# A change to a kernel

A Trainium2 kernel in raw Bass. Each change is traced through the code before it is run; then its result is given, and at the end why.

## The inputs

The reference program's inputs, by name, type and shape:

~~~text
x: float32 [64, 128, 128]
ctx_1024: float32 [64, 77, 128]
fside_BxSxS2_0: float32 [64, 128, 77]
mask_BxSxS2_ff0: float32 [64, 128, 77]
L0_attn_w_qkv: float32 [384, 128]
L0_attn_w_swiglu: float32 [256, 128]
L0_attn_w_out: float32 [128, 128]
L0_xattn_Wq: float32 [128, 128]
L0_xattn_bq: float32 [128]
L0_xattn_Wk: float32 [128, 128]
L0_xattn_bk: float32 [128]
L0_xattn_Wv: float32 [128, 128]
L0_xattn_bv: float32 [128]
L0_xattn_Wo: float32 [128, 128]
L0_xattn_bo: float32 [128]
L0_ffn_router_w: float32 [8, 128]
L0_ffn_expert_bias: float32 [8]
L0_ffn_w1: float32 [8, 256, 128]
L0_ffn_w3: float32 [8, 256, 128]
L0_ffn_w2: float32 [8, 128, 256]
L0_ffn_sw1: float32 [2, 256, 128]
L0_ffn_sw3: float32 [2, 256, 128]
L0_ffn_sw2: float32 [2, 128, 256]
L1_attn_W_in: float32 [128, 512]
L1_attn_b_in: float32 [512]
L1_attn_conv_w: float32 [256, 1, 4]
L1_attn_conv_b: float32 [256]
L1_attn_x_proj_w: float32 [256, 48]
L1_attn_dt_proj_w: float32 [16, 256]
L1_attn_dt_bias: float32 [256]
L1_attn_A_log: float32 [256, 16]
L1_attn_D_param: float32 [256]
L1_attn_W_out: float32 [256, 128]
L1_attn_b_out: float32 [128]
L1_xattn_Wq: float32 [128, 1024]
L1_xattn_bq: float32 [1024]
L1_xattn_Wk: float32 [128, 1024]
L1_xattn_bk: float32 [1024]
L1_xattn_Wv: float32 [128, 1024]
L1_xattn_bv: float32 [1024]
L1_xattn_Wo: float32 [1024, 128]
L1_xattn_bo: float32 [128]
L1_xattn_ln_gamma: float32 [128]
L1_xattn_ln_beta: float32 [128]
L1_ffn_w_gate: float32 [512, 128]
L1_ffn_w_up: float32 [512, 128]
L1_ffn_w_down: float32 [128, 512]
~~~

## The kernel

This version passes the check below. Parts that the changes do not touch are left out, as marked.

~~~python
from contextlib import ExitStack
import numpy as np
import concourse.bass as bass
from concourse import mybir
F32 = mybir.dt.float32
BF16 = mybir.dt.bfloat16
U32 = mybir.dt.uint32
ALU = mybir.AluOpType
ACT = mybir.ActivationFunctionType
AX = mybir.AxisListType
ds = bass.ds
B, T, D = 64, 128, 128
S2 = 77
GB = 4
NG = B // GB
# ... lines 16 to 28 left out
        self.sem = sem
        self.per_pass = per_pass
    def at(self, done, k):
        return done * self.per_pass + k
def behind(i, n):
    return not isinstance(i, int) or i >= n
def clear_spent(core, sp):
# ... lines 36 to 41 stand in the diff
        self.own, self.own_ctx = [], ExitStack()
    def sb(self, name, shape, dt=F32):
        return self.ctx.enter_context(self.nc.sbuf_tensor(name, shape, dt))
# ... lines 45 to 50 left out
    def sig(self, name, per_pass=1):
        self.own.append(Signal(self.own_ctx.enter_context(self.nc.semaphore(name)), per_pass))
        return self.own[-1]
# ... lines 54 to 111 left out
def phase_aft(core):
    nc = core.nc
    x = core.x
    with ExitStack() as ctx:
        def sb(name, shape, dt=F32):
            return ctx.enter_context(nc.sbuf_tensor(name, shape, dt))
# ... lines 118 to 120 left out
        def sig(name, per_pass=1):
            return core.sig(name, per_pass)
# ... lines 123 to 143 left out
        u_ps = ps("a_u_ps", [128, GT])
        g_ps = ps("a_g_ps", [128, GT])
        o_ps = v_ps
# ... lines 147 to 151 left out
        x_normed = sig("a_x_normed")
# ... lines 153 to 179 left out
        def on(g):
            return 0 <= g < NG
# ... lines 182 to 203 left out
        def _(pool):
# ... lines 205 to 211 left out
            def normalise(g):
                pool.wait_ge(x_rms.sem, x_rms.at(g, 1))
                if g >= 1:
                    pool.wait_ge(x_turned.sem, x_turned.at(g - 1, 1))
                nc.gpsimd.tensor_tensor(xn[:, :, :], x[:, g * GB:(g + 1) * GB, :],
                                        x_ms[:, :].unsqueeze(2).broadcast_to([128, GB, 128]),
                                        ALU.mult).then_inc(x_normed.sem, 1)
# ... lines 219 to 232 left out
            def step(g):
                if on(g + 4):
                    x_rms_of(g + 4)
                    normalise(g + 4)
                if on(g + 2):
                    k_rms_of(g + 2)
                    q_rms_of(g + 2)
# ... lines 240 to 242 left out
        def _(act):
            def square_x(g):
# ... lines 245 to 250 left out
                for j in range(GB):
                    last = nc.scalar.activation(square[:, 0, j, :], x[:, g * GB + j, :], ACT.Square,
                                                scale=D ** -0.5, accum_out=x_ms[:, j:j + 1])
# ... lines 254 to 259 left out
            def square_k(g):
                act.wait_ge(k_ready.sem, k_ready.at(g, 1))
                for j in range(GB):
                    last = nc.scalar.activation(square[:, 1, j, :], k_ps[:, j, :], ACT.Square,
                                                scale=D ** -0.5, accum_out=k_ms[:, j:j + 1])
# ... lines 265 to 366 left out
            def step(g):
                if on(g + 1):
                    weigh(g + 1)
                if on(g - 1):
                    hidden(g - 1)
                if on(g + 1):
                    mean_y(g + 1)
                if on(g - 1):
                    add_up(g - 1)
# ... lines 376 to 380 left out
            def turn_x(g):
                pe.wait_ge(x_normed.sem, x_normed.at(g, 1))
                if g >= 1:
                    pe.wait_ge(xnT_ready.sem, xnT_ready.at(g - 1, 1))
                if g >= 3:
                    pe.wait_ge(yT_ready.sem, yT_ready.at(g - 3, 1))
                for j in range(GB):
                    last = nc.tensor.transpose(turn_ps[:, j * 128:(j + 1) * 128], xn[:, j, :], core.ident[:, :])
                last.then_inc(x_turned.sem, 1)
# ... lines 390 to 476 left out
        def sb(name, shape, dt=F32):
            return ctx.enter_context(nc.sbuf_tensor(name, shape, dt))
# ... lines 479 to 481 left out
        def sig(name, per_pass=1):
            return core.sig(name, per_pass)
        shift = sb("b_shift", [128, B])
# ... lines 485 to 487 left out
        xs = sb("b_xs", [128, slots, 128])
# ... lines 489 to 497 left out
        s_ps = ps("b_s_ps", [128, quads, 512])
# ... lines 499 to 501 left out
        xT_ps, q_ps, k_ps = in_ps[:, 384:512], in_ps[:, 0:128], in_ps[:, 128:128 + S2]
# ... lines 503 to 508 left out
        x_normed = sig("b_x_normed")
# ... lines 510 to 528 left out
        x_steps = sig("b_x_steps", 2)
        def on(i, k):
            return not isinstance(i, int) or 0 <= i + k < B
        def around(eng, step):
            for i in range(-6, B + 1):
                step(i, i % slots)
# ... lines 535 to 576 left out
            def step(i, s):
                if on(i, 3):
                    lower(i + 3, (s + 3) % slots)
                if on(i, 2):
                    divide(i + 2, (s + 2) % slots)
                if on(i, 5):
                    add_side(i + 5, s)
                    add_bo(i + 5, s)
# ... lines 585 to 698 left out
            def turn_x(i, s):
                pe.wait_ge(x_normed.sem, x_normed.at(i, 1))
                if behind(i, 1):
                    pe.wait_ge(v_ready.sem, v_ready.at(i - 1, 1))
                nc.tensor.transpose(xT_ps, xs[:, s, :], core.ident[:, :]).then_inc(x_turned.sem, 1)
# ... lines 704 to 779 left out
        core.y_dram = nc.dram_tensor("m_y_scratch", [2 * B * T, D], F32, kind="Internal").ap()
# ... lines 781 to 788 left out
        def sb(name, shape, dt=F32):
            return ctx.enter_context(nc.sbuf_tensor(name, shape, dt))
# ... lines 791 to 793 left out
        def sig(name, per_pass=1):
            return core.sig(name, per_pass)
        ones = sb("m_ones", [128, 128])
        which = sb("m_which", [128, top_k, GB * routed])
        shift = sb("m_shift", [128, B])
        xs = sb("m_xs", [128, slots, top_k, GB, ROW])
# ... lines 800 to 816 left out
        silu = sb("m_silu", [128, 2, GT])
        h = sb("m_h", [128, 2, shared_units, GT])
        count = sb("m_count", [128, routed])
# ... lines 820 to 827 left out
        g_ps = ps("m_g_ps", [128, 2, GT])
        u_ps = ps("m_u_ps", [128, 2, GT])
        o_ps = ps("m_o_ps", [128, 2, GT])
# ... lines 831 to 836 left out
        shifted = sig("m_shifted", 2)
        x_normed = sig("m_x_normed")
# ... lines 839 to 850 left out
        silu_ready = sig("m_silu_ready", shared_units)
# ... lines 852 to 900 left out
            def normalise(g):
                if g >= slots:
                    act.wait_ge(left.sem, left.at(g - slots, 1))
                    all_scattered(act, g - slots)
                for j in range(GB):
                    i = g * GB + j
                    last = nc.scalar.activation(xs[:, g % slots, 0, j, 0:D], x[:, i, :], ACT.Identity,
                                                bias=shift[:, i:i + 1], scale=core.rstd[:, i:i + 1])
                last.then_inc(x_normed.sem, 1)
# ... lines 910 to 1025 left out
                def step(n):
                    dve.wait_ge(table_steps.sem, table_steps.at(0, n))
# ... lines 1028 to 1080 left out
            def turn_x(g):
                pe.wait_ge(x_normed.sem, x_normed.at(g, 1))
                if g >= 1:
                    pe.wait_ge(xT_ready.sem, xT_ready.at(g - 1, 1))
                for j in range(GB):
                    last = nc.tensor.transpose(turn_ps[:, j * 128:(j + 1) * 128], xs[:, g % slots, 0, j, 0:D],
                                               core.ident[:, :])
                last.then_inc(x_turned.sem, 1)
# ... lines 1089 to 1148 left out
        def sb(name, shape, dt=F32):
            return ctx.enter_context(nc.sbuf_tensor(name, shape, dt))
# ... lines 1151 to 1153 left out
        def sig(name, per_pass=1):
            return core.sig(name, per_pass)
# ... lines 1156 to 1158 left out
        silu = sb("e_silu", [128, halves, GT])
# ... lines 1160 to 1162 left out
        g_ps = ps("e_g_ps", [128, halves, GT])
        u_ps = ps("e_u_ps", [128, halves, GT])
        o_ps = ps("e_o_ps", [128, 2, GT])
# ... lines 1166 to 1171 left out
        silu_ready = sig("e_silu_ready", halves)
# ... lines 1173 to 1261 left out
            def turn_x(t):
                landed(pe, x_in, t)
                if t >= 1:
                    pe.wait_ge(xT_ready.sem, xT_ready.at(t - 1, 1))
                for j in range(GB):
                    last = nc.tensor.transpose(turn_ps[:, j * 128:(j + 1) * 128], xg[:, t % x_slots, j, 0:D],
                                               core.ident[:, :])
                last.then_inc(x_turned.sem, 1)
# ... lines 1270 to 1316 left out
        def sb(name, shape, dt=F32):
            return ctx.enter_context(nc.sbuf_tensor(name, shape, dt))
# ... lines 1319 to 1321 left out
        def sig(name, per_pass=1):
            return core.sig(name, per_pass)
# ... lines 1324 to 1329 left out
        shift = sb("s_shift", [128, B])
        xs = sb("s_xs", [128, GB, 128])
# ... lines 1332 to 1375 left out
        x_normed = sig("s_x_normed")
# ... lines 1377 to 1408 left out
        x_steps = sig("s_x_steps")
        def ahead(g, n):
            return not isinstance(g, int) or g + n < NG
        def around(eng, body):
            for g in range(NG):
                body(g, g % 2)
# ... lines 1415 to 1420 left out
        core.vp_dram = nc.dram_tensor("c_vp_scratch", [B * S2, 16 * 128], F32, kind="Internal").ap()
        lot_in = [sig(f"s_lot_in{n}", 16) for n in range(lot_slots)]
        core.lot_out = [sig(f"s_lot_out{n}", 16) for n in range(stages)]
# ... lines 1424 to 2181 left out
def phase_cross1(core):
# ... lines 2183 to 2191 left out
    with ExitStack() as ctx:
        def sb(name, shape, dt=F32):
            return ctx.enter_context(nc.sbuf_tensor(name, shape, dt))
        def ps(name, shape, dt=F32):
            return ctx.enter_context(nc.psum_tensor(name, shape, dt))
        core.next_signals()
        def sig(name, per_pass=1):
            return core.sig(name, per_pass)
        ctxT = sb("c_ctxT", [128, 2, GB * S2])
        xs = sb("c_xs", [128, 2, 128])
# ... lines 2202 to 2210 left out
        inner = sb("c_inner", [128, 2, 128])
        inner_stats = sb("c_inner_stats", [128, 6])
# ... lines 2213 to 2218 stand in the diff
        turn_ps = ps("c_turn_ps", [128, 2, 512])
# ... lines 2220 to 2225 stand in the diff
        kept = sig("c_kept")
# ... lines 2227 to 2240 left out
        scaled = sig("c_scaled", 2)
# ... lines 2242 to 2246 left out
        def on(i):
            return 0 <= i < B
# ... lines 2249 to 2270 left out
        def _(sp):
# ... lines 2272 to 2279 left out
            def load_values(i):
# ... lines 2281 to 2287 left out
                whole = 128 * (lumps - 1)
# ... lines 2289 to 2292 left out
            def step(i):
                if (i + ahead_k + 3) % GB == 0 and on(i + ahead_k + 3):
                    load_group((i + ahead_k + 3) // GB)
                if on(i + ahead_v):
                    load_values(i + ahead_v)
# ... lines 2298 to 2305 left out
        def _(pool):
            def keep(i):
                pool.wait_ge(x_normed.sem, x_normed.at(i, 1))
                nc.gpsimd.tensor_tensor(x[:, i, :], xs[:, i % 2, :], core.w["c_bo"][:, :],
                                        ALU.add).then_inc(kept.sem, 1)
# ... lines 2311 to 2333 left out
            def first_root(g):
# ... lines 2335 to 2340 left out
                nc.gpsimd.tensor_tensor(variance, variance, core.minus_half[:, own], ALU.pow).then_inc(first_rstd.sem, 1)
# ... lines 2342 to 2352 left out
                    inner_root(i)
# ... lines 2354 to 2359 stand in the diff
            def take_x(i):
# ... lines 2361 to 2363 left out
                nc.scalar.activation(xT[:, i % xT_slots, :], f_ps[:, x_no[i] % 2, 0:128],
                                     ACT.Copy, bias=1.0).then_inc(front_taken.sem, 1)
            def take_key(u, n):
# ... lines 2367 to 2371 left out
                nc.scalar.activation(k[:, g % 2, h, :], f_ps[:, mine % 2, 0:GB * S2], ACT.Identity,
                                     bias=core.key_bias[:, h:h + 1]).then_inc(front_taken.sem, 1)
# ... lines 2374 to 2379 left out
            def exp(i):
                act.wait_ge(lowered.sem, lowered.at(i, 1))
                nc.scalar.activation(p[:, i % p_slots, :, :], p[:, i % p_slots, :, :], ACT.Exp,
                                     scale=dk ** -0.5).then_inc(exped.sem, 1)
# ... lines 2384 to 2410 left out
        def _(dve):
# ... lines 2412 to 2420 left out
            def normalise(i):
                dve.wait_ge(first_rstd.sem, first_rstd.at(i // GB, 1))
                if i >= 2:
                    dve.wait_ge(kept.sem, kept.at(i - 2, 1))
                    dve.wait_ge(front_ready.sem, front_ready.at(x_no[i - 2], 1))
                nc.vector.tensor_scalar(xs[:, i % 2, :], x[:, i, :], first_mv[:, i, 0:1], first_mv[:, i, 1:2],
                                        ALU.subtract, ALU.mult).then_inc(x_normed.sem, 1)
# ... lines 2428 to 2439 left out
            def sums(i):
# ... lines 2441 to 2443 left out
                nc.vector.tensor_reduce(norm[:, i % 2, :], p[:, i % p_slots, :, :],
                                        AX.X, ALU.add).then_inc(norm_steps.sem, 1)
                dve.wait_ge(norm_steps.sem, norm_steps.at(i, 1))
                nc.vector.reciprocal(norm[:, i % 2, :], norm[:, i % 2, :]).then_inc(norm_steps.sem, 1)
            def inner_sum(i):
                dve.wait_ge(y_ready.sem, y_ready.at(i, 1))
                dve.wait_ge(kept.sem, kept.at(i, 1))
                if i >= 2:
                    dve.wait_ge(summed.sem, summed.at(i - 2, 1))
                nc.vector.tensor_tensor(inner[:, i % 2, :], y_ps, x[:, i, :], ALU.add).then_inc(inner_steps.sem, 1)
                dve.wait_ge(inner_steps.sem, inner_steps.at(i, 1))
                nc.vector.bn_stats(inner_stats[:, :], inner[:, i % 2, :]).then_inc(inner_steps.sem, 1)
# ... lines 2456 to 2458 left out
            def inner_norm(i):
                dve.wait_ge(inner_rstd.sem, inner_rstd.at(i, 1))
# ... lines 2461 to 2466 stand in the diff
            def step(i):
# ... lines 2468 to 2475 left out
                if on(i + ahead_x):
                    normalise(i + ahead_x)
# ... lines 2478 to 2481 left out
                if on(i - 2):
# ... lines 2483 to 2488 stand in the diff
            first_fold(1)
            over_steps(step)
            dve.wait_ge(measured.sem, measured.at(B - 1, 1))
            finish_statistics(core, dve, "c")
        @block.tensor
        def _(pe):
# ... lines 2495 to 2497 left out
            def turn_x(i):
                pe.wait_ge(x_normed.sem, x_normed.at(i, 1))
                follow(x_no[i])
                nc.tensor.transpose(f_ps[:, x_no[i] % 2, 0:128], xs[:, i % 2, :],
                                    core.ident[:, :]).then_inc(front_ready.sem, 1)
# ... lines 2503 to 2509 left out
            def make(units):
                for kind, what in units:
                    if kind == "key":
                        make_key(*what)
                    else:
                        turn_x(what)
            def score(i):
                g, e = i // GB, i % GB
                pe.wait_ge(front_taken.sem, front_taken.at(max(key_no[(g * GB + GB - 1, 3)], x_no[i]), 1))
                if i >= 1:
                    pe.wait_ge(lowered.sem, lowered.at(i - 1, 1))
                for r in range(banks):
                    last = nc.tensor.matmul(scores[:, r, :, :], xT[:, i % xT_slots, :],
                                            k[:, g % 2, per * r:per * (r + 1), S2 * e:S2 * (e + 1)],
                                            start=True, stop=True)
# ... lines 2525 to 2547 left out
            def step(i):
# ... lines 2549 to 2557 left out
                make(middle)
# ... lines 2559 to 2572 stand in the diff
        def sb(name, shape, dt=F32):
            return ctx.enter_context(nc.sbuf_tensor(name, shape, dt))
        def ps(name, shape, dt=F32):
            return ctx.enter_context(nc.psum_tensor(name, shape, dt))
# ... lines 2577 to 2597 stand in the diff
        h_scale = sb("q_h_scale", [128, 2, 2])
        h_back = sb("q_h_back", [128, 2, 2])
        hq = sb("q_hq", [128, 2, inner], BF16)
        hqT = sb("q_hqT", [128, 2, inner], BF16)
        stats = sb("q_stats", [128, GB, 6])
        mean = sb("q_mean", [128, GB])
# ... lines 2604 to 2622 stand in the diff
        xq_ready = sig("q_xq_ready")
        x_turned = sig("q_x_turned")
        xT_ready = sig("q_xT_ready")
        gu_ready = sig("q_gu_ready", 2)
        silu_ready = sig("q_silu_ready", 2)
        produced = sig("q_produced", 2)
# ... lines 2629 to 2633 left out
        o_ready = sig("q_o_ready", 2)
# ... lines 2635 to 2653 stand in the diff
        def _(sp):
            for g in range(NG):
                sp.wait_ge(result_ready.sem, result_ready.at(g, 1))
                sp.dma_start(core.out[ds(g * GB, GB), :, :].rearrange("b t d -> t b d"),
                             result[:, :, :]).then_inc(stored.sem, 16)
# ... lines 2659 to 2740 stand in the diff
                if s == 0 and e == 0:
                    act.wait_ge(back_ready.sem, back_ready.at(g, 1))
# ... lines 2743 to 2749 stand in the diff
                                     scale=h_scale[:, s, e:e + 1]).then_inc(rescaled.sem, 1)
            def copy_h(k, e):
                act.wait_ge(h_turned.sem, h_turned.at(k, e + 1))
                if behind(k, 1):
                    act.wait_ge(o_ready.sem, o_ready.at(k - 1, e + 1))
                nc.scalar.activation(hqT[:, e, :], hT_ps[e], ACT.Copy).then_inc(hT_ready.sem, 1)
            def step(g):
                for s in range(2):
                    k = 2 * g + s
                    for e in range(2):
                        if on(k, 1):
# ... lines 2761 to 2829 stand in the diff
                                        apply_absolute_value=True).then_inc(h_steps.sem, 1)
            def whole_h(k, s, e):
# ... lines 2832 to 2838 stand in the diff
                nc.vector.tensor_scalar(h_top[:, s, :], h_top[:, s, :], 1e-5, 1.0 / 127.0, ALU.max,
                                        ALU.mult).then_inc(h_steps.sem, 1)
                dve.wait_ge(h_steps.sem, h_steps.at(k, 3))
                nc.vector.reciprocal(h_scale[:, s, :], h_top[:, s, :]).then_inc(h_steps.sem, 1)
            def back_h(k, s):
# ... lines 2844 to 2846 left out
                nc.vector.tensor_tensor(h_back[:, s, :], h_top[:, s, :], w_mean[:, 2:3].broadcast_to([128, 2]),
                                        ALU.mult).then_inc(h_steps.sem, 1)
# ... lines 2849 to 2855 stand in the diff
                                                   ALU.mult, ALU.add).then_inc(added.sem, 1)
                if behind(g, 1):
                    dve.wait_ge(fin_steps.sem, fin_steps.at(g - 1, 1))
                for e in range(2):
                    dve.wait_ge(added.sem, added.at(k, e + 1))
                    dve.sem_inc(stat_begun.sem, 1)
                    last = nc.vector.bn_stats(stats[:, 2 * s + e, :],
                                              x[:, ds(g * GB + 2 * s + e, 1), :].rearrange("p a d -> p (a d)"))
                last.then_inc(stat_ready.sem, 1)
            def step(g):
                for s in range(2):
# ... lines 2867 to 2894 stand in the diff
                    pe.wait_ge(xT_ready.sem, xT_ready.at(g - 1, 1))
                for j in range(GB):
                    last = nc.tensor.transpose(xT_ps[:, 128 * j:128 * (j + 1)], xq[:, j, :], ident16[:, :])
                last.then_inc(x_turned.sem, 1)
            def up(k, g, s, e):
                pe.wait_ge(xT_ready.sem, xT_ready.at(g, 1))
# ... lines 2901 to 2908 stand in the diff
                if behind(k, 1):
                    pe.wait_ge(hT_ready.sem, hT_ready.at(k - 1, e + 1))
                for b in range(inner_blocks):
                    cols = slice(128 * b, 128 * (b + 1))
                    last = nc.tensor.transpose(hT_ps[e][:, cols], hq[:, e, cols], ident16[:, :])
                last.then_inc(h_turned.sem, 1)
            def down(k, e):
# ... lines 2916 to 2918 left out
                for b in range(inner_blocks):
                    cols = slice(128 * b, 128 * (b + 1))
                    last = nc.tensor.matmul(o_ps[:, 128 * e:128 * (e + 1)], hqT[:, e, cols], ternary[:, 2, cols],
                                            start=(b == 0), stop=(b == inner_blocks - 1))
                last.then_inc(o_ready.sem, 1)
# ... lines 2924 to 2936 stand in the diff
            around(pe, step)
def build(nc, ins, out):
    with ExitStack() as ctx:
        core = Core(nc, ctx, ins, out)
        core.x = core.sb("x", [128, B, 128])
        core.stats = core.sb("stats", [128, B, 6])
        core.mean = core.sb("mean", [128, B])
        core.rstd = core.sb("rstd", [128, B])
        core.stat_gap = core.sb("stat_gap", [128, B])
        core.stat_root = core.sb("stat_root", [128, B])
        core.stat_turn = core.sb("stat_turn", [128, B])
        core.minus_half = core.sb("minus_half", [128, B])
        core.euler = core.sb("euler", [128, 32])
        core.ln_eps = core.sb("ln_eps", [128, 1])
        core.neg_rate = core.sb("neg_rate", [128, 2, 16])
        core.rms_eps = core.sb("rms_eps", [128, 2 * GB])
        core.key_bias = core.sb("key_bias", [128, 16])
        core.folded = ctx.enter_context(nc.semaphore("folded"))
        core.rooted = ctx.enter_context(nc.semaphore("rooted"))
        core.rows_dram = nc.dram_tensor("m_rows_scratch", [FILLS * 128 * FILL_ROWS, ROW], F32, kind="Internal").ap()
        core.filled = Landed(ctx.enter_context(nc.semaphore("filled")), FILLS)
        core.x_early = [Landed(ctx.enter_context(nc.semaphore(f"x_early{g}")), 1) for g in range(EARLY)]
        core.w = {}
        core.landed = {phase: Landed(ctx.enter_context(nc.semaphore(f"weights_{phase}")), len(names))
                       for phase, names in WEIGHTS.items()}
        def place(phases, within):
            for phase in phases:
                for name in WEIGHTS[phase]:
                    keep = ctx if name == "ident" else within
                    core.w[name] = keep.enter_context(nc.sbuf_tensor(f"w_{name}", list(ins[name].shape), F32))
        place("sc", ctx)
        with ExitStack() as layer0:
            place("abm", layer0)
            core.fill = layer0.enter_context(nc.sbuf_tensor("fill", [128, FILL_ROWS, ROW], F32))
            core.ident, core.upper = core.w["ident"], core.w["upper"]
# ... lines 2972 to 2974 left out
# ... lines 2975 to 2980 stand in the diff
        core.own_ctx.close()
class Landed:
    def __init__(self, sem, count):
        self.sem = sem
        self.value = 16 * count
# ... lines 2986 to 3076 left out
~~~

## The check

Each version is built for the chip and then run in the instruction-level simulator with its race detector on. The run must end, and the outputs must be finite and agree with the reference within bounds. A version can fail by a data race, a semaphore race, a deadlock, NaN or inf, wrong values, a read of memory that it has not written, or a refusal by the build. The simulator fills memory that was never written with NaN and refuses most reads of bytes that still belong to an earlier tile.

## Change 1, to the kernel above

~~~diff
--- before.py
+++ after.py
@@ -36,6 +36,7 @@
     for signal in core.spent:
         sp.sem_clear(signal.sem)
 class Core:
+    to_whole = 1.5 * 2.0 ** 23
     def __init__(self, nc, ctx, ins, out):
         self.nc, self.ctx, self.ins, self.out = nc, ctx, ins, out
         self.spent, self.spent_ctx = [], ExitStack()
@@ -2213,6 +2214,10 @@
         inner_mv = sb("c_inner_mv", [128, 2, 2])
         spare = sb("c_spare", [128, 1])
         first_mv = sb("c_first_mv", [128, B, 2])
+        ones = sb("c_ones", [128, 128])
+        w_sum = sb("c_w_sum", [128, 3])
+        w_scale = sb("c_w_scale", [128, 3])
+        ternary_of = [core.w[name] for name in ("q_wg", "q_wu", "q_wd")]
         vp_dram, lot_out = core.vp_dram, core.lot_out
         units = -(-B * S2 // 128) * heads * 128 // 512
         s_ps = ps("c_s_ps", [128, banks, 512])
@@ -2220,6 +2225,10 @@
         f_ps = ps("c_f_ps", [128, 2, 512])
         y_ps = turn_ps[:, 1, 0:128]
         scores = s_ps[:, :, 0:per * S2].rearrange("p r (j s) -> p r j s", s=S2)
+        sum_ps = s_ps[:, 0, 384:387]
+        ones_ready = sig("c_ones_ready")
+        prep_steps = sig("c_prep_steps", 8)
+        sum_ready = sig("c_sum_ready")
         loaded = sig("c_loaded", 16)
         vp_in = [sig(f"c_vp_in{n}", 32) for n in range(vp_slots)]
         x_normed = sig("c_x_normed")
@@ -2354,6 +2363,8 @@
             first_root(0)
             first_root(1)
             nc.gpsimd.tensor_tensor(beta_less_bo[:, :], core.w["c_beta"][:, :], core.w["c_bo"][:, :], ALU.subtract)
+            nc.gpsimd.memset(core.whole[:, :], core.to_whole)
+            nc.gpsimd.memset(ones[:, :], 1.0).then_inc(ones_ready.sem, 1)
             over_steps(step)
         @block.scalar
         def _(act):
@@ -2461,6 +2472,31 @@
                 nc.vector.tensor_scalar(inner[:, i % 2, :], inner[:, i % 2, :], inner_mv[:, i % 2, 0:1],
                                         inner_mv[:, i % 2, 1:2], ALU.subtract,
                                         ALU.mult).then_inc(inner_steps.sem, 1)
+            def sum_weights():
+                dve.wait_ge(core.landed["q"].sem, core.landed["q"].value)
+                for n, w in enumerate(ternary_of):
+                    last = nc.vector.tensor_reduce(w_sum[:, n:n + 1], w[:, :], AX.X, ALU.add,
+                                                   apply_absolute_value=True)
+                last.then_inc(prep_steps.sem, 1)
+                nc.vector.tensor_copy(core.ident16[:, :], core.ident[:, :])
+            def round_weights():
+                dve.wait_ge(sum_ready.sem, sum_ready.at(0, 1))
+                nc.vector.tensor_scalar(core.w_mean[:, :], sum_ps, 1.0 / (D * 512), 1e-5, ALU.mult,
+                                        ALU.max).then_inc(prep_steps.sem, 1)
+                dve.wait_ge(prep_steps.sem, prep_steps.at(0, 2))
+                nc.vector.reciprocal(w_scale[:, :], core.w_mean[:, :]).then_inc(prep_steps.sem, 1)
+                dve.wait_ge(prep_steps.sem, prep_steps.at(0, 3))
+                for n, w in enumerate(ternary_of):
+                    last = nc.vector.tensor_scalar(w[:, :], w[:, :], w_scale[:, n:n + 1], core.to_whole,
+                                                   ALU.mult, ALU.add)
+                last.then_inc(prep_steps.sem, 1)
+                dve.wait_ge(prep_steps.sem, prep_steps.at(0, 4))
+                for n, w in enumerate(ternary_of):
+                    last = nc.vector.tensor_scalar(w[:, :], w[:, :], core.to_whole, 1.0, ALU.subtract, ALU.min)
+                last.then_inc(prep_steps.sem, 1)
+                dve.wait_ge(prep_steps.sem, prep_steps.at(0, 5))
+                for n, w in enumerate(ternary_of):
+                    nc.vector.tensor_scalar(core.ternary[:, n, :], w[:, :], -1.0, None, ALU.max)
             def measure(i):
                 dve.wait_ge(summed.sem, summed.at(i, 1))
                 nc.vector.bn_stats(core.stats[:, i, :], x[:, i, :]).then_inc(measured.sem, 1)
@@ -2483,6 +2519,10 @@
                     measure(i - 2)
                 if on(i):
                     inner_sum(i)
+                if i == -4:
+                    sum_weights()
+                if i == -2:
+                    round_weights()
             first_stats(0)
             first_fold(0)
             first_stats(1)
@@ -2559,14 +2599,16 @@
                 if on(i):
                     mix(i)
                 make(late)
+                if i == -3:
+                    pe.wait_ge(ones_ready.sem, ones_ready.at(0, 1))
+                    pe.wait_ge(prep_steps.sem, prep_steps.at(0, 1))
+                    nc.tensor.matmul(sum_ps, ones[:, :], w_sum[:, :], start=True, stop=True).then_inc(sum_ready.sem, 1)
             over_steps(step)
 def phase_quantised(core):
     nc = core.nc
     x = core.x
     inner_blocks = 4
     inner = inner_blocks * 128
-    to_whole = 1.5 * 2.0 ** 23
-    names = ("q_wg", "q_wu", "q_wd")
     pairs = B // 2
     half_n = D // 2
     with ExitStack() as ctx:
@@ -2577,21 +2619,14 @@
         core.next_signals()
         def sig(name, per_pass=1):
             return core.sig(name, per_pass)
-        ones = sb("q_ones", [128, 128])
-        ident16 = sb("q_ident16", [128, 128], BF16)
-        w_sum = sb("q_w_sum", [128, 3])
-        w_mean = sb("q_w_mean", [128, 3])
-        w_scale = sb("q_w_scale", [128, 3])
-        w_scaled = sb("q_w_scaled", [128, 3, inner])
-        ternary = sb("q_ternary", [128, 3, inner], BF16)
-        whole = sb("q_whole", [128, 1])
-        xs = sb("q_xs", [128, GB, 128])
-        x_top = sb("q_x_top", [128, GB])
-        x_scale = sb("q_x_scale", [128, GB])
-        x_back = sb("q_x_back", [128, GB, 2])
+        ident16, ternary, w_mean, whole = core.ident16, core.ternary, core.w_mean, core.whole
+        shift = sb("q_shift", [128, B])
+        x_top = sb("q_x_top", [128, 2, GB])
+        x_scale = sb("q_x_scale", [128, 2, GB])
+        x_back = sb("q_x_back", [128, 2, GB, 2])
         x_scaled = sb("q_x_scaled", [128, GB, 128])
         xq = sb("q_xq", [128, GB, 128], BF16)
-        xqT = sb("q_xqT", [128, GB, 128], BF16)
+        xqT = sb("q_xqT", [128, 2, GB, 128], BF16)
         silu = sb("q_silu", [128, 2, inner])
         h = sb("q_h", [128, 2, 2, inner])
         h_top = sb("q_h_top", [128, 2, 2])
@@ -2604,19 +2639,15 @@
         gap = sb("q_gap", [128, GB])
         spread = sb("q_spread", [128, GB])
         rstd = sb("q_rstd", [128, GB])
+        offset = sb("q_offset", [128, GB])
         result = sb("q_result", [128, GB, 128])
         g_ps = ps("q_g_ps", [128, 2, inner])
         u_ps = ps("q_u_ps", [128, 2, inner])
         hT_ps = [ps(f"q_hT_ps{e}", [128, 2 * inner], BF16)[:, 0:inner] for e in range(2)]
         xT_ps = ps("q_xT_ps", [128, 2 * GB * 128], BF16)[:, 0:GB * 128]
         o_ps = ps("q_o_ps", [128, 512])
-        sum_ps = o_ps[:, 0:3]
-        ones_ready = sig("q_ones_ready")
-        x_centred = sig("q_x_centred")
-        prep_steps = sig("q_prep_steps", 6)
-        sum_ready = sig("q_sum_ready")
+        shifted = sig("q_shifted")
         x_normed = sig("q_x_normed")
-        kept = sig("q_kept")
         x_steps = sig("q_x_steps", 3)
         back_ready = sig("q_back_ready")
         scaled = sig("q_scaled")
@@ -2635,19 +2666,13 @@
         added = sig("q_added", 2)
         stat_begun = sig("q_stat_begun", 2)
         stat_ready = sig("q_stat_ready")
-        scalar_begun = sig("q_scalar_begun", 4)
-        fin_steps = sig("q_fin_steps", 5)
-        centred = sig("q_centred")
+        fin_steps = sig("q_fin_steps", 7)
         result_ready = sig("q_result_ready")
         stored = sig("q_stored", 16)
         def on(k, d, count=pairs):
-            return not isinstance(k, int) or 0 <= k + d < count
+            return 0 <= k + d < count
         def around(eng, step):
-            for g in range(-2, 2):
-                step(g)
-            with eng.Fori(2, NG - 2) as g:
-                step(g)
-            for g in range(NG - 2, NG + 2):
+            for g in range(-4, NG + 2):
                 step(g)
         block = ctx.enter_context(nc.Block())
         @block.sync
@@ -2659,82 +2684,60 @@
             sp.wait_ge(stored.sem, stored.at(NG - 1, 16))
         @block.gpsimd
         def _(pool):
-            nc.gpsimd.memset(whole[:, :], to_whole)
-            nc.gpsimd.memset(ones[:, :], 1.0).then_inc(ones_ready.sem, 1)
-            def normalise(g):
-                if behind(g, 1):
-                    pool.wait_ge(scaled.sem, scaled.at(g - 1, 1))
-                    pool.wait_ge(kept.sem, kept.at(g - 1, 1))
-                nc.gpsimd.tensor_tensor(xs[:, :, :], x[:, ds(g * GB, GB), :],
-                                        core.mean[:, ds(g * GB, GB)].unsqueeze(2).broadcast_to([128, GB, 128]),
-                                        ALU.subtract).then_inc(x_centred.sem, 1)
-                pool.wait_ge(x_centred.sem, x_centred.at(g, 1))
-                nc.gpsimd.tensor_tensor(xs[:, :, :], xs[:, :, :],
-                                        core.rstd[:, ds(g * GB, GB)].unsqueeze(2).broadcast_to([128, GB, 128]),
-                                        ALU.mult).then_inc(x_normed.sem, 1)
-            def keep(g):
-                pool.wait_ge(x_normed.sem, x_normed.at(g, 1))
-                pool.sem_inc(scalar_begun.sem, 1)
-                nc.gpsimd.tensor_copy(x[:, ds(g * GB, GB), :], xs[:, :, :]).then_inc(kept.sem, 1)
             def finish(g):
                 mean_even, spread_even = stats[:, :, 1], stats[:, :, 2]
                 mean_odd, spread_odd = stats[:, :, 4], stats[:, :, 5]
                 pool.wait_ge(stat_ready.sem, stat_ready.at(2 * g + 1, 1))
-                if behind(g, 1):
-                    pool.wait_ge(centred.sem, centred.at(g - 1, 1))
-                    pool.wait_ge(result_ready.sem, result_ready.at(g - 1, 1))
                 nc.gpsimd.tensor_tensor(gap[:, :], mean_even, mean_odd, ALU.subtract)
                 nc.gpsimd.tensor_tensor(mean[:, :], mean_even, mean_odd, ALU.add)
                 nc.gpsimd.tensor_tensor(spread[:, :], spread_even, spread_odd, ALU.add).then_inc(fin_steps.sem, 1)
                 pool.wait_ge(fin_steps.sem, fin_steps.at(g, 1))
-                pool.sem_inc(scalar_begun.sem, 1)
-                nc.gpsimd.tensor_scalar(mean[:, :], mean[:, :], 0.5, None, ALU.mult)
+                nc.gpsimd.tensor_scalar(mean[:, :], mean[:, :], -0.5, None, ALU.mult)
                 nc.gpsimd.tensor_tensor(gap[:, :], gap[:, :], gap[:, :], ALU.mult).then_inc(fin_steps.sem, 1)
                 pool.wait_ge(fin_steps.sem, fin_steps.at(g, 2))
-                pool.sem_inc(scalar_begun.sem, 1)
                 nc.gpsimd.tensor_scalar(gap[:, :], gap[:, :], half_n / 2.0, None, ALU.mult).then_inc(fin_steps.sem, 1)
                 pool.wait_ge(fin_steps.sem, fin_steps.at(g, 3))
                 nc.gpsimd.tensor_tensor(spread[:, :], spread[:, :], gap[:, :], ALU.add).then_inc(fin_steps.sem, 1)
                 pool.wait_ge(fin_steps.sem, fin_steps.at(g, 4))
-                pool.sem_inc(scalar_begun.sem, 1)
                 nc.gpsimd.tensor_scalar(spread[:, :], spread[:, :], 1.0 / D, LN_EPS, ALU.mult,
                                         ALU.add).then_inc(fin_steps.sem, 1)
                 pool.wait_ge(fin_steps.sem, fin_steps.at(g, 5))
-                nc.gpsimd.tensor_tensor(rstd[:, :], spread[:, :], core.minus_half[:, 0:GB], ALU.pow)
-                if behind(g, 1):
+                nc.gpsimd.tensor_tensor(rstd[:, :], spread[:, :], core.minus_half[:, 0:GB],
+                                        ALU.pow).then_inc(fin_steps.sem, 1)
+                pool.wait_ge(fin_steps.sem, fin_steps.at(g, 6))
+                nc.gpsimd.tensor_tensor(offset[:, :], mean[:, :], rstd[:, :], ALU.mult).then_inc(fin_steps.sem, 1)
+                pool.wait_ge(fin_steps.sem, fin_steps.at(g, 7))
+                if g >= 1:
                     pool.wait_ge(stored.sem, stored.at(g - 1, 16))
-                nc.gpsimd.tensor_tensor(result[:, :, :], x[:, ds(g * GB, GB), :],
-                                        mean[:, :].unsqueeze(2).broadcast_to([128, GB, 128]),
-                                        ALU.subtract).then_inc(centred.sem, 1)
-                pool.wait_ge(centred.sem, centred.at(g, 1))
-                nc.gpsimd.tensor_tensor(result[:, :, :], result[:, :, :],
-                                        rstd[:, :].unsqueeze(2).broadcast_to([128, GB, 128]),
-                                        ALU.mult).then_inc(result_ready.sem, 1)
-            def step(g):
-                for s in range(2):
-                    if s == 0 and on(g, 2, NG):
-                        normalise(g + 2)
-                        keep(g + 2)
-                    if s == 1 and on(g, -1, NG):
-                        finish(g - 1)
-            around(pool, step)
+                for j in range(GB):
+                    last = nc.gpsimd.tensor_scalar(result[:, j, :], x[:, g * GB + j, :], rstd[:, j:j + 1],
+                                                   offset[:, j:j + 1], ALU.mult, ALU.add)
+                last.then_inc(result_ready.sem, 1)
+            for g in range(NG):
+                finish(g)
         @block.scalar
         def _(act):
+            def normalise(g):
+                if g == 0:
+                    act.wait_ge(shifted.sem, shifted.at(0, 1))
+                for i in range(g * GB, (g + 1) * GB):
+                    last = nc.scalar.activation(x[:, i, :], x[:, i, :], ACT.Identity, bias=shift[:, i:i + 1],
+                                                scale=core.rstd[:, i:i + 1])
+                last.then_inc(x_normed.sem, 1)
             def rescale_x(g):
                 act.wait_ge(x_steps.sem, x_steps.at(g, 3))
-                if isinstance(g, int) and g == 0:
-                    act.wait_ge(ones_ready.sem, ones_ready.at(0, 1))
-                if behind(g, 1):
+                act.wait_ge(x_normed.sem, x_normed.at(g, 1))
+                if g >= 1:
                     act.wait_ge(xq_ready.sem, xq_ready.at(g - 1, 1))
                 for j in range(GB):
-                    last = nc.scalar.activation(x_scaled[:, j, :], xs[:, j, :], ACT.Identity, bias=whole[:, 0:1],
-                                                scale=x_scale[:, j:j + 1])
+                    last = nc.scalar.activation(x_scaled[:, j, :], x[:, g * GB + j, :], ACT.Identity,
+                                                bias=whole[:, 0:1], scale=x_scale[:, g % 2, j:j + 1])
                 last.then_inc(scaled.sem, 1)
             def copy_x(g):
                 act.wait_ge(x_turned.sem, x_turned.at(g, 1))
-                if behind(g, 1):
-                    act.wait_ge(gu_ready.sem, gu_ready.at(2 * g - 1, 2))
-                nc.scalar.activation(xqT[:, :, :].rearrange("p b t -> p (b t)"), xT_ps,
+                if g >= 2:
+                    act.wait_ge(gu_ready.sem, gu_ready.at(2 * (g - 2) + 1, 2))
+                nc.scalar.activation(xqT[:, g % 2, :, :].rearrange("p b t -> p (b t)"), xT_ps,
                                      ACT.Copy).then_inc(xT_ready.sem, 1)
             def gate(k, g, s, e):
                 act.wait_ge(gu_ready.sem, gu_ready.at(k, e + 1))
@@ -2743,7 +2746,7 @@
                 if behind(k, 1):
                     act.wait_ge(produced.sem, produced.at(k - 1, e + 1))
                 nc.scalar.activation(silu[:, e, :], g_ps[:, e, :], ACT.Silu,
-                                     scale=x_back[:, 2 * s + e, 0:1]).then_inc(silu_ready.sem, 1)
+                                     scale=x_back[:, g % 2, 2 * s + e, 0:1]).then_inc(silu_ready.sem, 1)
             def rescale_h(k, s, e):
                 act.wait_ge(h_steps.sem, h_steps.at(k, 4))
                 nc.scalar.activation(h[:, s, e, :], h[:, s, e, :], ACT.Identity, bias=whole[:, 0:1],
@@ -2761,69 +2764,51 @@
                             gate(k + 1, g + s, 1 - s, e)
                         if on(k, 0):
                             rescale_h(k, s, e)
-                    if s == 1 and on(g, 2, NG):
+                    if s == 0 and on(g, 2, NG):
                         rescale_x(g + 2)
+                    if s == 1 and on(g, 4, NG):
+                        normalise(g + 4)
                     if on(k, 0):
                         copy_h(k, 0)
-                        copy_h(k, 1)
                     if s == 1 and on(g, 2, NG):
                         copy_x(g + 2)
+                    if on(k, 0):
+                        copy_h(k, 1)
             around(act, step)
         @block.vector
         def _(dve):
-            for n, name in enumerate(names):
-                last = nc.vector.tensor_reduce(w_sum[:, n:n + 1], core.w[name][:, :], AX.X, ALU.add,
-                                               apply_absolute_value=True)
-            last.then_inc(prep_steps.sem, 1)
-            nc.vector.tensor_copy(ident16[:, :], core.ident[:, :])
-            dve.wait_ge(sum_ready.sem, sum_ready.at(0, 1))
-            nc.vector.tensor_scalar(w_mean[:, :], sum_ps, 1.0 / (D * inner), 1e-5, ALU.mult,
-                                    ALU.max).then_inc(prep_steps.sem, 1)
-            dve.wait_ge(prep_steps.sem, prep_steps.at(0, 2))
-            nc.vector.reciprocal(w_scale[:, :], w_mean[:, :]).then_inc(prep_steps.sem, 1)
-            dve.wait_ge(prep_steps.sem, prep_steps.at(0, 3))
-            for n, name in enumerate(names):
-                last = nc.vector.tensor_scalar(w_scaled[:, n, :], core.w[name][:, :], w_scale[:, n:n + 1], to_whole,
-                                               ALU.mult, ALU.add)
-            last.then_inc(prep_steps.sem, 1)
-            dve.wait_ge(prep_steps.sem, prep_steps.at(0, 4))
-            nc.vector.tensor_scalar(w_scaled[:, :, :], w_scaled[:, :, :], to_whole, 1.0, ALU.subtract,
-                                    ALU.min).then_inc(prep_steps.sem, 1)
-            dve.wait_ge(prep_steps.sem, prep_steps.at(0, 5))
-            nc.vector.tensor_scalar(ternary[:, :, :], w_scaled[:, :, :], -1.0, None,
-                                    ALU.max).then_inc(prep_steps.sem, 1)
+            nc.vector.scalar_tensor_tensor(shift[:, :], core.mean[:, :], -1.0, core.rstd[:, :],
+                                           ALU.mult, ALU.mult).then_inc(shifted.sem, 1)
             def peak_x(g):
                 dve.wait_ge(x_normed.sem, x_normed.at(g, 1))
-                if behind(g, 1):
-                    dve.wait_ge(back_ready.sem, back_ready.at(g - 1, 1))
-                nc.vector.tensor_reduce(x_top[:, :], xs[:, :, :], AX.X, ALU.max,
+                nc.vector.tensor_reduce(x_top[:, g % 2, :], x[:, g * GB:(g + 1) * GB, :], AX.X, ALU.max,
                                         apply_absolute_value=True).then_inc(x_steps.sem, 1)
                 dve.wait_ge(x_steps.sem, x_steps.at(g, 1))
-                nc.vector.tensor_scalar(x_top[:, :], x_top[:, :], 1e-5, 1.0 / 127.0, ALU.max,
+                nc.vector.tensor_scalar(x_top[:, g % 2, :], x_top[:, g % 2, :], 1e-5, 1.0 / 127.0, ALU.max,
                                         ALU.mult).then_inc(x_steps.sem, 1)
                 dve.wait_ge(x_steps.sem, x_steps.at(g, 2))
-                if behind(g, 1):
-                    dve.wait_ge(scaled.sem, scaled.at(g - 1, 1))
-                nc.vector.reciprocal(x_scale[:, :], x_top[:, :]).then_inc(x_steps.sem, 1)
+                if g >= 2:
+                    dve.wait_ge(scaled.sem, scaled.at(g - 2, 1))
+                nc.vector.reciprocal(x_scale[:, g % 2, :], x_top[:, g % 2, :]).then_inc(x_steps.sem, 1)
             def back_x(g):
                 dve.wait_ge(x_steps.sem, x_steps.at(g, 2))
-                if behind(g, 1):
-                    dve.wait_ge(silu_ready.sem, silu_ready.at(2 * g - 1, 2))
-                    dve.wait_ge(produced.sem, produced.at(2 * g - 1, 2))
-                nc.vector.tensor_tensor(x_back[:, :, :], x_top[:, :].unsqueeze(2).broadcast_to([128, GB, 2]),
+                if g >= 2:
+                    dve.wait_ge(silu_ready.sem, silu_ready.at(2 * g - 3, 2))
+                nc.vector.tensor_tensor(x_back[:, g % 2, :, :], x_top[:, g % 2, :].unsqueeze(2).broadcast_to([128, GB, 2]),
                                         w_mean[:, 0:2].unsqueeze(1).broadcast_to([128, GB, 2]),
                                         ALU.mult).then_inc(back_ready.sem, 1)
             def whole_x(g):
                 dve.wait_ge(scaled.sem, scaled.at(g, 1))
-                if behind(g, 1):
+                if g >= 1:
                     dve.wait_ge(x_turned.sem, x_turned.at(g - 1, 1))
-                nc.vector.tensor_scalar(xq[:, :, :], x_scaled[:, :, :], to_whole, 127.0, ALU.subtract,
+                nc.vector.tensor_scalar(xq[:, :, :], x_scaled[:, :, :], core.to_whole, 127.0, ALU.subtract,
                                         ALU.min).then_inc(xq_ready.sem, 1)
-            def product(k, s, e):
+            def product(k, g, s, e):
                 dve.wait_ge(silu_ready.sem, silu_ready.at(k, e + 1))
                 if behind(k, 2):
                     dve.wait_ge(hq_ready.sem, hq_ready.at(k - 2, e + 1))
-                nc.vector.scalar_tensor_tensor(h[:, s, e, :], u_ps[:, e, :], x_back[:, 2 * s + e, 1:2], silu[:, e, :],
+                nc.vector.scalar_tensor_tensor(h[:, s, e, :], u_ps[:, e, :], x_back[:, g % 2, 2 * s + e, 1:2],
+                                               silu[:, e, :],
                                                ALU.mult, ALU.mult).then_inc(produced.sem, 1)
                 dve.wait_ge(produced.sem, produced.at(k, e + 1))
                 nc.vector.tensor_reduce(h_top[:, s, e:e + 1], h[:, s, e, :], AX.X, ALU.max,
@@ -2832,7 +2817,7 @@
                 dve.wait_ge(rescaled.sem, rescaled.at(k, e + 1))
                 if behind(k, 1):
                     dve.wait_ge(h_turned.sem, h_turned.at(k - 1, e + 1))
-                nc.vector.tensor_scalar(hq[:, e, :], h[:, s, e, :], to_whole, 127.0, ALU.subtract,
+                nc.vector.tensor_scalar(hq[:, e, :], h[:, s, e, :], core.to_whole, 127.0, ALU.subtract,
                                         ALU.min).then_inc(hq_ready.sem, 1)
             def scales_h(k, s):
                 dve.wait_ge(h_steps.sem, h_steps.at(k, 2))
@@ -2849,7 +2834,6 @@
             def leave(k, g, s):
                 dve.wait_ge(o_ready.sem, o_ready.at(k, 2))
                 dve.wait_ge(h_steps.sem, h_steps.at(k, 5))
-                dve.wait_ge(kept.sem, kept.at(g, 1))
                 for e in range(2):
                     here = x[:, ds(g * GB + 2 * s + e, 1), :].rearrange("p a d -> p (a d)")
                     nc.vector.scalar_tensor_tensor(here, o_ps[:, 128 * e:128 * (e + 1)], h_back[:, s, e:e + 1], here,
@@ -2867,28 +2851,24 @@
                     k = 2 * g + s
                     for e in range(2):
                         if on(k, 1):
-                            product(k + 1, 1 - s, e)
+                            product(k + 1, g + s, 1 - s, e)
                         if on(k, 0):
                             whole_h(k, s, e)
                     if on(k, 1):
                         scales_h(k + 1, 1 - s)
-                    if s == 1 and on(g, 2, NG):
-                        whole_x(g + 2)
                     if s == 0 and on(g, 1, NG):
                         back_x(g + 1)
-                    if s == 0 and on(g, 2, NG):
-                        peak_x(g + 2)
+                    if s == 1 and on(g, 3, NG):
+                        peak_x(g + 3)
                     if on(k, -1):
                         leave(k - 1, g - 1 + s, 1 - s)
                     if on(k, 1):
                         back_h(k + 1, 1 - s)
+                    if s == 0 and on(g, 2, NG):
+                        whole_x(g + 2)
             around(dve, step)
         @block.tensor
         def _(pe):
-            pe.wait_ge(ones_ready.sem, ones_ready.at(0, 1))
-            pe.wait_ge(prep_steps.sem, prep_steps.at(0, 1))
-            nc.tensor.matmul(sum_ps, ones[:, :], w_sum[:, :], start=True, stop=True).then_inc(sum_ready.sem, 1)
-            pe.wait_ge(prep_steps.sem, prep_steps.at(0, 6))
             def turn_x(g):
                 pe.wait_ge(xq_ready.sem, xq_ready.at(g, 1))
                 if behind(g, 1):
@@ -2901,8 +2881,8 @@
                 if behind(k, 1):
                     pe.wait_ge(silu_ready.sem, silu_ready.at(k - 1, e + 1))
                     pe.wait_ge(produced.sem, produced.at(k - 1, e + 1))
-                nc.tensor.matmul(g_ps[:, e, :], xqT[:, 2 * s + e, :], ternary[:, 0, :], start=True, stop=True)
-                nc.tensor.matmul(u_ps[:, e, :], xqT[:, 2 * s + e, :], ternary[:, 1, :],
+                nc.tensor.matmul(g_ps[:, e, :], xqT[:, g % 2, 2 * s + e, :], ternary[:, 0, :], start=True, stop=True)
+                nc.tensor.matmul(u_ps[:, e, :], xqT[:, g % 2, 2 * s + e, :], ternary[:, 1, :],
                                  start=True, stop=True).then_inc(gu_ready.sem, 1)
             def turn_h(k, e):
                 pe.wait_ge(hq_ready.sem, hq_ready.at(k, e + 1))
@@ -2924,13 +2904,13 @@
             def step(g):
                 for s in range(2):
                     k = 2 * g + s
+                    if s == 1 and on(g, 2, NG):
+                        turn_x(g + 2)
                     for e in range(2):
                         if on(k, 2):
                             up(k + 2, g + 1, s, e)
                         if on(k, 0):
                             turn_h(k, e)
-                    if s == 1 and on(g, 2, NG):
-                        turn_x(g + 2)
                     if on(k, 0):
                         down(k, 0)
                         down(k, 1)
@@ -2975,6 +2955,10 @@
             phase_moe(core)
         phase_scan(core)
         place("q", ctx)
+        core.ident16 = core.sb("q_ident16", [128, 128], BF16)
+        core.ternary = core.sb("q_ternary", [128, 3, 512], BF16)
+        core.w_mean = core.sb("q_w_mean", [128, 3])
+        core.whole = core.sb("q_whole", [128, 1])
         phase_cross1(core)
         phase_quantised(core)
         core.spent_ctx.close()
~~~

### Trace

1. The hunks, in order.
- `Core.to_whole` becomes a class constant.
- cross1 gains SBUF `ones`, `w_sum`, `w_scale`, the view `sum_ps = s_ps[:, 0, 384:387]`, and semaphores `c_ones_ready`, `c_prep_steps`, `c_sum_ready`.
- cross1 Pool: memsets of `core.whole` and `ones`.
- cross1 DVE: `sum_weights` at i=-4, `round_weights` at i=-2; the q weights are scaled in place, `core.ternary` is written.
- cross1 PE: a matmul into `sum_ps` at the end of step -3.
- quantised: preparation removed; `x_top`, `x_scale`, `x_back`, `xqT` get two slots (g % 2); `shift`, `offset` are new; `xs`, `kept`, `centred`, `x_centred`, `scalar_begun` go; `fin_steps` counts 7; the loop is unrolled over -4..17.
- Pool `finish` rewritten; ACT normalises `x` in place; DVE and PE steps reordered.
- build: four persistent SBUF tensors.

2. Does `sum_ps` overlap the scores? `sum_ps` is bank 0 of `s_ps`, columns 384, 385, 386. `scores = s_ps[:, :, 0:per * S2]`. `key_bias` of width 16 and `16 * 128` in `vp_dram` point to 16 heads; `per` is defined in left-out lines. PSUM in cross1: `turn_ps` 2 banks, `f_ps` 2 banks, so `banks` is at most 4. With 4 banks and per=4 the scores span 0..307 and the bytes are disjoint; per=5 would reach column 384. Either way the two share bank 0, on all 128 partitions.

3. Order of the accesses to bank 0. PE writes `sum_ps` at the end of step -3 and increments `sum_ready`. DVE waits `sum_ready` ≥ 1 at the end of its step -2, then reads `sum_ps` with `tensor_scalar(core.w_mean...)` and increments `prep_steps` to 2. The read follows the write. PE's only wait on `prep_steps` is for value 1, which comes from `sum_weights`, before the read. The removed block had `pe.wait_ge(prep_steps..., 6)` behind the matmul; the new PE hunk has no such wait.

4. What holds `score(0)` back? Its printed waits: `front_taken` for the keys of group 0 and `x_no[0]`, and `lowered` only `if i >= 1`. `front_taken` is incremented by ACT in `take_x` and `take_key`. The chain to DVE runs through `turn_x` waiting `x_normed`, raised by `normalise(i + ahead_x)`. `max(key_no[(3, 3)], x_no[0])` concerns early front units. For `score(0)` to follow the read, that unit would have to come behind a `normalise` issued in DVE step -1 or later. DVE `inner_sum(i)` runs at step i behind `y_ready(i)` from `mix(i)` in PE step i; between `score(i)` and `mix(i)` stand lower, exp, sums, scaling and a transpose, so the score runs a few steps ahead of `mix`. The lookahead and `ahead_x` stand in left-out lines.

5. Two placements. If `score(0)` is issued after the sum matmul (step -2 or -1), no printed wait puts its `start=True` write into bank 0 behind DVE's read of `sum_ps` in step -2. `normalise(0)` must precede `turn_x(0)`, `take_x(0)` and `score(0)`, so it is issued by DVE before `round_weights`, and the chain does not cover the read. If `score(0)` is issued at step -3 or earlier, the sum matmul writes bank 0 while DVE's lowering reads the scores: the matmul waits only `ones_ready` and `prep_steps` 1, neither on `lowered`. DVE's read of `sum_ps` at the end of step -2 also stands beside the next score, whose wait `lowered(i-1)` is raised earlier in that DVE step. The Trainium skill, page "PSUM — Partial Sum Buffer", states that a TensorE write and a VectorE read on one bank and quadrant collide even on disjoint columns, and that guarding goes by bank. Only a score(0) at step -1 or later tied to a late `normalise` would close it, and the printed lines show none. This is a bank conflict left open.

6. Remaining cross1 additions. `w_sum` waits `landed["q"]`. The three in-place passes on `w` are chained by `prep_steps` 3, 4, 5: counts 1 (sum), 2 (mean), 3 (reciprocal), 4, 5; per_pass 8 matters only for pass 0. `over_steps` range is left out; `first_root(0)` and lookahead loads suggest negative steps exist. `core.whole`, `ident16`, `ternary` carry no increment and are read in the next phase; the ordering rests on the block end, in left-out lines. `D * 512` equals `D * inner`.

7. Quantised x path. `shift = -mean*rstd`, ACT waits `shifted`, computes `x*rstd+shift`: same value. ACT order: `normalise(0)` at step -4, `normalise(1)` at -3, `rescale_x(0)` at -2 s=0. DVE: `peak_x(0)` at -3 s=1, `whole_x(0)` at -2 s=0, `peak_x(1)` at -2 s=1. PE: `turn_x(0)` at -2 s=1; ACT: `copy_x(0)` at -2 s=1; PE: `up(0)` at step -1 s=0. Each wait is met by an earlier slot; no cycle.

8. Slots. `x_top[g%2]`: `peak_x(g)` at step g-3 s=1 overwrites the slot read by `back_x(g-2)` at step g-3 s=0. The dropped `back_ready` wait leaves a same-engine write after read; between them `product(k+1)` waits `silu_ready` of gate k+1=2g-4, group g-2, s=0, e=0, which waits `back_ready(g-2)`. Closed for g ≥ 2. `x_steps` stays 3 per g in order. `x_scale` is guarded by `scaled(g-2)`. `xqT[g%2]` waits `gu_ready(2g-3, 2)`, the last `up` of group g-2. `x_back[g%2]` waits `silu_ready(2g-3, 2)`; the DVE readers `product(2g-3)` were followed by their own `produced` waits.

9. `leave(k)` writes `x` without `kept`. Readers `rescale_x(g)` and `peak_x(g)` precede it through scaled → xq_ready → x_turned → xT_ready → gu_ready → o_ready. Closed by that chain.

10. `finish`. Seven increments per g match per_pass 7. `leave` waits `fin_steps(g-1, 1)`, still right. `mean*-0.5`, `offset = mean*rstd`, `x*rstd+offset` is the layer norm. The waits on `centred` and `result_ready(g-1)` are gone: `mean`, `gap`, `spread` are covered by `fin_steps(g-1, 7)`; `rstd(g)` overwrites what the result ops of g-1 read, before the `stored(g-1)` wait. That is a same-engine write after read, with five Pool waits between but none on `result_ready`: a second possible race, met later. `mean` is covered by increment 2 on the following op. `stored` waits match the passing form.

11. Weighing. No build refusal shows; SBUF growth is small and the total cannot be formed. First in time is the `s_ps` bank 0 sharing in cross1 between PE score or sum matmuls and DVE reads, open in both likely placements; second, the `rstd` overwrite in `finish`. Both are data races. The forecast is a data race, with a pass possible if left-out lines order `score(0)`.

Verdict before the run: it fails with a data race (chance of passing: 30 in 100).

### Result

The version failed with a data race.

~~~text
PsumBankConflict: PSUM bank conflict (core 0): DVE READ(c_s_ps) and the earlier PE WRITE(c_s_ps) both use PSUM bank 0, partitions 0-31, and nothing orders them: the earlier instruction is PE instruction #5455 and engine DVE is only synchronized with PE instructions through #5452.
Prior Instruction I-30776 :  PE Matmult wait:S[c_lowered]>=1 out=[dt.float32@c_s_ps_set:[[2048, 128], [1, 308]]] in=[dt.float32@c_k_set+77:[[9856, 128], [308, 4], [1, 77]], dt.float32@c_xT_set+128:[[512, 128], [1, 128]]] start_tensor_calc=True stop_tensor_calc=True tile_size=(128, 128) tile_position=(0, 0) 
Current Instruction I-28836 : DVE TensorScalarPtr wait:S[c_sum_ready]>=1 out=[dt.float32@q_w_mean_set:[[3, 128], [1, 3]]] in=[dt.float32@c_s_ps_set+384:[[2048, 128], [1, 3]], 0.0000152587890625, 0.00001] op0=AluOpType.mult reverse0=False op1=AluOpType.max reverse1=False apply_transpose=False is_tensor_scalar_addr=False is_scalar_tensor_tensor=False is_tensor_tensor_scan=False negate_second_output=False  update:S[c_prep_steps]++1
~~~

## Trying a fix

Step 5 found it: the DVE instruction waiting `c_sum_ready` reads `s_ps` columns 384 to 386 in `round_weights`; the PE write waiting `c_lowered` is `score(1)`, #5455, columns 0 to 307 of bank 0. DVE is ordered only through #5452. No wait on `result_ready` stands before the `rstd` write, as step 10 says.

~~~diff
--- before.py
+++ after.py
@@ -2522,5 +2522,5 @@
                 if i == -4:
                     sum_weights()
-                if i == -2:
+                if i == -3:
                     round_weights()
             first_stats(0)
@@ -2604,4 +2604,5 @@
                     pe.wait_ge(prep_steps.sem, prep_steps.at(0, 1))
                     nc.tensor.matmul(sum_ps, ones[:, :], w_sum[:, :], start=True, stop=True).then_inc(sum_ready.sem, 1)
+                    pe.wait_ge(prep_steps.sem, prep_steps.at(0, 2))
             over_steps(step)
 def phase_quantised(core):
@@ -2703,4 +2704,6 @@
                                         ALU.add).then_inc(fin_steps.sem, 1)
                 pool.wait_ge(fin_steps.sem, fin_steps.at(g, 5))
+                if g >= 1:
+                    pool.wait_ge(result_ready.sem, result_ready.at(g - 1, 1))
                 nc.gpsimd.tensor_tensor(rstd[:, :], spread[:, :], core.minus_half[:, 0:GB],
                                         ALU.pow).then_inc(fin_steps.sem, 1)
~~~

PE waits for `prep_steps` 2, which the read of `sum_ps` raises, before any PE work of step -2. DVE now reads at the end of step -3, so that wait should not depend on `lower(0)`, likely in step -2. The risk is a deadlock if the left-out steps are skewed, or a score issued before step -2. The `rstd` wait counts an increment already issued. Other faults in the quantised phase may still be hidden. Chance of passing: 76 in 100.

The patched version passed the check.

The pass confirms that the order through `prep_steps` 2 closes the reported conflict, and that moving `round_weights` to step -3 does not deadlock. The patched version was not run on a chip. This is a cure: it gives up overlap of PE's later work with the read. The forecast's step placement rested on left-out lines. The `rstd` wait was not tested alone and may be more order than needed. That DVE can reach the read without a later PE step also rests on left-out lines and is borne out only by the pass.

## Why change 1 failed

The Trainium skill, page "PSUM — Partial Sum Buffer", states the rule: two engines that access one bank and quadrant at the same time collide even on disjoint columns. Before the change the sum lay in `o_ps`, and PE waited for `prep_steps` 6 behind the sum matmul. On a chip, if the two accesses overlap in time, this raises `PSUM_COLLISION` and can corrupt the read, here `w_mean` (not run).

The trace in hindsight. Step 5 decided it: it names the reported pair, the read of `sum_ps` beside the next score. The message settles step 2's guess: `per` is 4, with 4 banks (2048 / 512). Steps 2, 4 and 6 rested on left-out lines, and the printed lines do not settle which placement of `score(0)` holds. Step 6 has two slips: only two of the three passes write `w` in place, since the third writes `core.ternary`, and per_pass 8 has no effect at pass 0, where `at(0, k)` is k.

Step 10 miscounts "five Pool waits between": there are six, `stat_ready` plus `fin_steps` 1 to 5. No run reported its "second possible race" on `rstd`, which step 11 counts as a data race. The patched version adds a wait there, so its pass does not show whether the code without it would race; the `fin_steps` waits on later Pool instructions over the same partitions likely order it already. Step 5's other pair, the sum matmul against the lowering, was not reported, although the sum matmul and the first lowering both came before the reported read, so those two were likely already ordered through left-out lines.

To carry over. When a small matmul output is placed in spare columns of a PSUM bank that another loop writes, check that its reader is ordered against every matmul into that bank on the quadrants it reads, the later ones included. A wait on its own producer is not enough.
